# A change to a kernel

A Trainium2 kernel in Tile for eight cores. Each change is traced through the code before it is run; then its result is given, and at the end why.

## The inputs

From the reference program:

~~~python
kernel_name = 'mk_recurrent_d1_jaxref_r8_7c90e2'
~~~

The reference program's inputs, by name, type and shape, before any split over the cores:

~~~text
L0_attn_x: bfloat16 [4, 1024, 256]
L0_attn_q_w: bfloat16 [256, 256]
L0_attn_q_b: bfloat16 [256]
L0_attn_k_w: bfloat16 [256, 256]
L0_attn_k_b: bfloat16 [256]
L0_attn_v_w: bfloat16 [256, 256]
L0_attn_v_b: bfloat16 [256]
L0_attn_o_w: bfloat16 [256, 256]
L0_attn_o_b: bfloat16 [256]
L0_ffn_gate_w: bfloat16 [256, 8]
L0_ffn_fc1_w: bfloat16 [8, 256, 256]
L0_ffn_fc1_b: bfloat16 [8, 256]
L0_ffn_fc2_w: bfloat16 [8, 256, 256]
L0_ffn_fc2_b: bfloat16 [8, 256]
L0_ffn_alpha: bfloat16 [8]
~~~

## The kernel

This version passes the check below.

~~~python
from contextlib import ExitStack
import concourse.bass as bass
from concourse import mybir
F32 = mybir.dt.float32
BF16 = mybir.dt.bfloat16
U32 = mybir.dt.uint32
ACTF = mybir.ActivationFunctionType
ALU = mybir.AluOpType
ENG = mybir.EngineType
SHIFT = 38.0
EPS = 1e-5
def input_shard_spec():
    return {"L0_attn_x": (("core_a", "core_b"), None, None)}
def kernel(tc, ins, outs):
    nc = tc.nc
    out = outs[0]
    x = ins["L0_attn_x"]
    with ExitStack() as st:
        st.enter_context(nc.allow_low_precision(reason="bf16 operands, fp32 accumulation"))
        st.enter_context(nc.allow_non_contiguous_dma(reason="small bias loads"))
        sb = st.enter_context(tc.sbuf_pool(name="sb", bufs=1))
        wk = st.enter_context(tc.sbuf_pool(name="wk", bufs=2))
        pb = st.enter_context(tc.sbuf_pool(name="pb", bufs=3))
        big = st.enter_context(tc.psum_pool(name="big", bufs=3))
        sm = st.enter_context(tc.psum_pool(name="sm", bufs=1))
        dram = st.enter_context(tc.tile_pool(name="dr", bufs=1, space=bass.MemoryType.DRAM))
        st.enter_context(tc.manual_schedule(
            engines={ENG.PE, ENG.Activation, ENG.DVE, ENG.Pool}))
        xr = x[0].rearrange("(j p) d -> p j d", p=128)
        xa = sb.tile([128, 8, 256], BF16, name="xa")
        wnat = {n: sb.tile([128, 2, 256], BF16, name=f"w{n}n") for n in "qkvo"}
        qraw = sb.tile([1, 4, 4, 16], BF16, name="qraw")
        kraw = sb.tile([1, 4, 4, 16], BF16, name="kraw")
        vrow = sb.tile([1, 256], BF16, name="vrow")
        qrow = sb.tile([1, 4, 4, 32], BF16, name="qrow")
        krow = sb.tile([1, 4, 4, 32], BF16, name="krow")
        gwt = sb.tile([128, 2, 8], BF16, name="gwt")
        f1 = sb.tile([128, 8, 2, 256], BF16, name="f1")
        f2 = sb.tile([128, 8, 2, 256], BF16, name="f2")
        fb1 = sb.tile([128, 8, 2], BF16, name="fb1")
        alp = sb.tile([128, 8], BF16, name="alp")
        def load_x(eng, t):
            js = slice(2 * t, 2 * t + 2)
            eng.dma_start(out=xa[:, js, :], in_=xr[:, js, :])
        def load_w(eng, n):
            eng.dma_start(
                out=wnat[n][:],
                in_=ins[f"L0_attn_{n}_w"][:, :].rearrange("(c p) d -> p c d", p=128),
            )
        def load_f(eng, t_, n, e):
            eng.dma_start(
                out=t_[:, e : e + 4],
                in_=ins[f"L0_ffn_{n}_w"][e : e + 4].rearrange("e (c p) i -> p e c i", p=128),
            )
        load_x(nc.sync, 0)
        nc.scalar.dma_start(
            out=qraw[:], in_=ins["L0_attn_q_b"][:].rearrange("(o t g d) -> o t g d", o=1, t=4, g=4)
        )
        load_x(nc.sync, 1)
        nc.scalar.dma_start(
            out=kraw[:], in_=ins["L0_attn_k_b"][:].rearrange("(o t g d) -> o t g d", o=1, t=4, g=4)
        )
        load_w(nc.sync, "q")
        load_w(nc.scalar, "k")
        load_x(nc.sync, 2)
        load_x(nc.scalar, 3)
        load_w(nc.sync, "v")
        nc.scalar.dma_start(
            out=gwt[:], in_=ins["L0_ffn_gate_w"][:, :].rearrange("(c p) e -> p c e", p=128)
        )
        nc.scalar.dma_start(out=vrow[:], in_=ins["L0_attn_v_b"][:].partition_broadcast(1))
        every = sb.tile([128, 4, 8, 256], BF16, name="every")
        cc = st.enter_context(
            tc.collective(replica_groups=[list(range(8))], shared_outs=[every[:]], sems=3)
        )
        pid = nc.partition_id()
        h = pid % 2
        xo = sb.tile([128, 4, 256], BF16, name="xo")
        xor = x[0].rearrange("(t p h) d -> h p t d", t=4, p=128, h=2)
        nc.sync.dma_start(out=xo[:], in_=xor[bass.ds(h, 1)][0])
        load_f(nc.sync, f1, "fc1", 0)
        nc.sync.dma_start(
            out=fb1[:], in_=ins["L0_ffn_fc1_b"][:, :].rearrange("e (c p) -> p e c", p=128)
        )
        load_f(nc.sync, f1, "fc1", 4)
        nc.sync.dma_start(out=alp[:], in_=ins["L0_ffn_alpha"][:].partition_broadcast(128))
        load_w(nc.sync, "o")
        load_f(nc.sync, f2, "fc2", 0)
        load_f(nc.sync, f2, "fc2", 4)
        def iota(ap, pat, base=0, cm=0):
            nc.gpsimd.iota(ap, pat, base=base, channel_multiplier=cm,
                           allow_small_or_imprecise_dtypes=True)
        pidx = sb.tile([128, 1], F32, name="pidx")
        idc = sb.tile([128, 128], F32, name="idc")
        jlo = sb.tile([128, 128], F32, name="jlo")
        irow = sb.tile([1, 128], F32, name="irow")
        thr = sb.tile([128, 1], F32, name="thr")
        par = sb.tile([128, 8], F32, name="par")
        mhalf = sb.tile([128, 4], F32, name="mhalf")
        hsrc = sb.tile([128, 2], F32, name="hsrc")
        wqT = sb.tile([128, 2, 16, 32], BF16, name="wqT")
        wkT = sb.tile([128, 2, 16, 32], BF16, name="wkT")
        VA = sb.tile([128, 8, 16, 17], BF16, name="VA")
        ones = sb.tile([128, 128], BF16, name="ones")
        cmb = sb.tile([128, 4, 32], BF16, name="cmb")
        cT = sb.tile([128, 4, 128], BF16, name="cT")
        fb2 = sb.tile([128, 256], BF16, name="fb2")
        obr = sb.tile([128, 256], BF16, name="obr")
        PO = [sb.tile([128, 4, 4, 128], BF16, name=f"po{i}") for i in range(2)]
        one1 = sb.tile([1, 128], BF16, name="one1")
        e17r = sb.tile([1, 4, 32], BF16, name="e17r")
        e0r = sb.tile([1, 4, 32], BF16, name="e0r")
        ident = sb.tile([128, 128], BF16, name="ident")
        hv = sb.tile([128, 1], F32, name="hv")
        perm = sb.tile([128, 128], BF16, name="perm")
        jrow16 = sb.tile([1, 128], BF16, name="jrow16")
        irow16 = sb.tile([1, 128], BF16, name="irow16")
        mA = sb.tile([128, 2, 128], BF16, name="mA")
        mB = sb.tile([128, 2, 64], BF16, name="mB")
        iota(pidx[:], [[0, 1]], cm=1)
        iota(idc[:], [[1, 128]])
        iota(jlo[:, 0:64], [[2, 64]])
        iota(jlo[:, 64:128], [[2, 64]], base=1)
        nc.vector.memset(hsrc[:, 0:1], 0.0)
        nc.vector.memset(hsrc[:, 1:2], 1.0)
        nc.vector.memset(mhalf[:], -0.5)
        nc.vector.memset(qrow[:], 0.0)
        nc.vector.memset(krow[:], 0.0)
        nc.vector.memset(qrow[:, :, :, 0:1], 1.0)
        nc.vector.memset(krow[:, :, :, 17:18], 1.0)
        nc.vector.memset(wqT[:], 0.0)
        nc.vector.tensor_scalar(out=ident[:], in0=idc[:], scalar1=pidx[:], scalar2=None,
                                op0=ALU.is_equal)
        nc.gpsimd.memset(one1[:], 1.0)
        nc.gpsimd.memset(e17r[:], 0.0)
        nc.gpsimd.memset(e17r[:, :, 17:18], 1.0)
        nc.gpsimd.memset(e0r[:], 0.0)
        nc.gpsimd.memset(e0r[:, :, 0:1], -1.0)
        iota(irow[:], [[2, 128]])
        nc.gpsimd.memset(wkT[:], 0.0)
        def c_perm():
            nc.vector.tensor_copy(out=hv[:], in_=hsrc[:, bass.ds(h, 1)])
            nc.vector.tensor_scalar(out=jlo[:, 0:64], in0=jlo[:, 0:64], scalar1=hv[:],
                                    scalar2=None, op0=ALU.add)
            nc.vector.tensor_scalar(out=jlo[:, 64:128], in0=jlo[:, 64:128], scalar1=hv[:],
                                    scalar2=None, op0=ALU.subtract)
            nc.vector.tensor_scalar(out=perm[:], in0=jlo[:], scalar1=pidx[:], scalar2=None,
                                    op0=ALU.is_equal)
        def c_rows():
            nc.vector.tensor_copy(out=jrow16[:], in_=jlo[0:1, :])
            nc.vector.tensor_scalar(out=irow16[:], in0=irow[:], scalar1=hv[0:1, :], scalar2=None,
                                    op0=ALU.add)
            nc.vector.tensor_copy(out=qrow[:, :, :, 1:17], in_=qraw[:])
            nc.vector.tensor_scalar(out=krow[:, :, :, 1:17], in0=kraw[:], scalar1=0.25,
                                    scalar2=None, op0=ALU.mult)
        def mask_consts():
            for b in range(2):
                thb = sb.tile([128, 1], F32, name=f"thb{b}")
                nc.vector.tensor_scalar(out=thb[:], in0=thr[:], scalar1=2.0 * b, scalar2=hv[:],
                                        op0=ALU.add, op1=ALU.add)
                nc.vector.tensor_scalar(out=mB[:, b, :], in0=jlo[:, 0:64], scalar1=thb[:],
                                        scalar2=None, op0=ALU.is_equal)
                nc.vector.tensor_scalar(out=mA[:, b, :], in0=jlo[:], scalar1=thb[:],
                                        scalar2=-1.0e30, op0=ALU.is_gt, op1=ALU.mult)
        def pool1():
            for g in range(4):
                iota(thr[32 * g : 32 * g + 32, :], [[0, 1]], cm=4)
            nc.gpsimd.memset(VA[:, :, :, 0:1], 1.0)
        def pool2():
            nc.gpsimd.memset(PO[0][:, :, :, 0:64], 0.0)
            nc.gpsimd.memset(ones[:], 1.0)
            iota(par[:], [[1, 8]])
        def pool3():
            nc.gpsimd.memset(cmb[:], 0.0)
            nc.gpsimd.memset(cT[:], 0.0)
            nc.gpsimd.memset(fb2[:], 0.0)
            nc.gpsimd.dma_start(out=fb2[0:8, :], in_=ins["L0_ffn_fc2_b"][:, :])
            nc.gpsimd.memset(obr[:], 0.0)
            nc.gpsimd.dma_start(out=obr[0:1, :], in_=ins["L0_attn_o_b"][:].partition_broadcast(1))
            nc.gpsimd.memset(PO[1][:, :, :, 0:64], 0.0)
        CQ = sb.tile([128, 4, 128], F32, name="CQ")
        CK = sb.tile([128, 4, 128], F32, name="CK")
        def cq_ck():
            cp = big.tile([128, 2, 4, 128], F32, name="big", tag="big")
            for T in range(4):
                nc.tensor.matmul(out=cp[:, 0, T, :], lhsT=qrow[:, T].rearrange("o g d -> o (g d)"),
                                 rhs=one1[:], start=True, stop=False)
                nc.tensor.matmul(out=cp[:, 0, T, :], lhsT=e17r[:].rearrange("o g d -> o (g d)"),
                                 rhs=jrow16[:], start=False, stop=True)
                nc.tensor.matmul(out=cp[:, 1, T, :], lhsT=krow[:, T].rearrange("o g d -> o (g d)"),
                                 rhs=one1[:], start=True, stop=False)
                nc.tensor.matmul(out=cp[:, 1, T, :], lhsT=e0r[:].rearrange("o g d -> o (g d)"),
                                 rhs=irow16[:], start=False, stop=True)
            nc.scalar.activation(out=CQ[:], in_=cp[:, 0], func=ACTF.Copy)
            nc.scalar.activation(out=CK[:], in_=cp[:, 1], func=ACTF.Copy)
        wvT = sb.tile([128, 2, 256], BF16, name="wvT")
        woT = sb.tile([128, 2, 256], BF16, name="woT")
        def wtrans(n):
            tag = "mm" if n in "qv" else "oacc"
            ps = sm.tile([128, 2, 256], BF16, name=tag, tag=tag)
            for oc in range(2):
                for kc in range(2):
                    nc.tensor.transpose(
                        out=ps[:, kc, oc * 128 : (oc + 1) * 128],
                        in_=wnat[n][:, oc, kc * 128 : (kc + 1) * 128],
                        identity=ident[:],
                    )
            if n in "qk":
                nc.scalar.activation(
                    out=(wqT if n == "q" else wkT)[:, :, :, 1:17],
                    in_=ps[:].rearrange("p c (h d) -> p c h d", d=16),
                    func=ACTF.Copy, scale=1.0 if n == "q" else 0.25,
                )
            else:
                nc.scalar.activation(out=(wvT if n == "v" else woT)[:], in_=ps[:], func=ACTF.Copy)
        xn = sb.tile([128, 8, 256], BF16, name="xn")
        xnT = sb.tile([128, 2, 8, 128], BF16, name="xnT")
        QT = sb.tile([128, 4, 8, 128], BF16, name="QT")
        KT = sb.tile([128, 4, 4, 128], BF16, name="KT")
        lnb = {}
        def ln_stats(t):
            st6 = wk.tile([128, 2, 6], F32, name="st6")
            mv = wk.tile([128, 2, 2], F32, name="mv")
            rs = wk.tile([128, 2], F32, name="rs")
            for i in range(2):
                nc.vector.bn_stats(out=st6[:, i, :], in_=xa[:, 2 * t + i, :])
                nc.vector.bn_aggr(out=mv[:, i, :], in_=st6[:, i, :])
            nc.vector.tensor_scalar(out=rs[:], in0=mv[:, :, 1], scalar1=EPS, scalar2=None,
                                    op0=ALU.add)
            nc.gpsimd.tensor_tensor(out=rs[:], in0=rs[:], in1=mhalf[:, 0:2], op=ALU.pow)
            lnb[t] = (mv, rs)
        def ln_apply(t):
            mv, rs = lnb[t]
            for i in range(2):
                nc.vector.tensor_scalar(
                    out=xn[:, 2 * t + i, :], in0=xa[:, 2 * t + i, :], scalar1=mv[:, i, 0:1],
                    scalar2=rs[:, i : i + 1], op0=ALU.subtract, op1=ALU.mult,
                )
        def trans(t):
            ps = big.tile([128, 2, 2, 128], F32, name="big", tag="big")
            for kc in range(2):
                for i in range(2):
                    nc.tensor.matmul(
                        out=ps[:, kc, i, :], lhsT=xn[:, 2 * t + i, kc * 128 : (kc + 1) * 128],
                        rhs=perm[:], start=True, stop=True,
                    )
            nc.scalar.activation(out=xnT[:, :, 2 * t : 2 * t + 2, :], in_=ps[:], func=ACTF.Copy)
        qps = {}
        kvs = {}
        def q_mm(t):
            qp = qps[t] = big.tile([128, 4, 256], F32, name="big", tag="big")
            for T in range(4):
                for kc in range(2):
                    nc.tensor.matmul(
                        out=qp[:, T, :], lhsT=wqT[:, kc, 4 * T : 4 * T + 4, :],
                        rhs=xnT[:, kc, 2 * t : 2 * t + 2, :], start=kc == 0, stop=kc == 1,
                    )
        def q_ev(t):
            nc.vector.tensor_tensor(
                out=QT[:, :, 2 * t : 2 * t + 2, :],
                in0=qps[t][:].rearrange("p t (j c) -> p t j c", j=2),
                in1=CQ[:].unsqueeze(2).to_broadcast([128, 4, 2, 128]), op=ALU.add,
            )
        def kv_mm(t):
            kv = kvs[t] = big.tile([128, 2, 512], F32, name="big", tag="big")
            kp = kv[:, 0].rearrange("p (t c) -> p t c", t=4)
            for T in range(4):
                for kc in range(2):
                    nc.tensor.matmul(
                        out=kp[:, T, :], lhsT=wkT[:, kc, 4 * T : 4 * T + 4, :],
                        rhs=xnT[:, kc, 2 * t : 2 * t + 2, 0:64], start=kc == 0, stop=kc == 1,
                    )
            vp = kv[:, 1].rearrange("p (j c) -> p j c", j=2)
            for i in range(2):
                for kc in range(2):
                    nc.tensor.matmul(
                        out=vp[:, i, :], lhsT=xnT[:, kc, 2 * t + i, :], rhs=wvT[:, kc, :],
                        start=kc == 0, stop=False,
                    )
                nc.tensor.matmul(out=vp[:, i, :], lhsT=one1[:], rhs=vrow[:], start=False, stop=True)
        def k_ev(t):
            nc.vector.tensor_tensor(
                out=KT[:, :, t, :], in0=kvs[t][:, 0].rearrange("p (t c) -> p t c", t=4),
                in1=CK[:], op=ALU.add)
        def v_ev(t):
            nc.scalar.activation(
                out=VA[:, 2 * t : 2 * t + 2, :, 1:17],
                in_=kvs[t][:, 1].rearrange("p (j h d) -> p j h d", j=2, d=16), func=ACTF.Copy)
        xoT = sb.tile([128, 2, 512], BF16, name="xoT")
        G = sb.tile([128, 8, 512], BF16, name="G")
        fb1f = sb.tile([128, 8, 2], F32, name="fb1f")
        def router_pe():
            ps = big.tile([128, 2, 512], F32, name="big", tag="big")
            for kc in range(2):
                for J in range(8):
                    nc.tensor.matmul(
                        out=ps[:, kc, 64 * J : 64 * J + 64],
                        lhsT=xa[:, J, kc * 128 : (kc + 1) * 128], rhs=perm[:, 0:64],
                        start=True, stop=True)
            nc.scalar.activation(out=xoT[:], in_=ps[:], func=ACTF.Copy)
        def router_lg():
            lgp = sm.tile([128, 5, 8], F32, name="mm", tag="mm")
            for t in range(4):
                for kc in range(2):
                    nc.tensor.matmul(out=lgp[:, t, :], lhsT=xoT[:, kc, 128 * t : 128 * t + 128],
                                     rhs=gwt[:, kc, :], start=kc == 0, stop=kc == 1)
            for kc in range(2):
                nc.tensor.matmul(out=lgp[:, 4, :], lhsT=ones[:], rhs=gwt[:, kc, :],
                                 start=kc == 0, stop=kc == 1)
            return lgp
        def router_dve(lgp):
            nc.vector.tensor_copy(out=fb1f[:], in_=fb1[:])
            st2 = sb.tile([128, 4, 6], F32, name="st2")
            mv2 = sb.tile([128, 4, 2], F32, name="mv2")
            rs2 = sb.tile([128, 4], F32, name="rs2")
            for t in range(4):
                nc.vector.bn_stats(out=st2[:, t, :], in_=xo[:, t, :])
                nc.vector.bn_aggr(out=mv2[:, t, :], in_=st2[:, t, :])
            nc.vector.tensor_scalar(out=rs2[:], in0=mv2[:, :, 1], scalar1=EPS, scalar2=None,
                                    op0=ALU.add)
            nc.gpsimd.tensor_tensor(out=rs2[:], in0=rs2[:], in1=mhalf[:], op=ALU.pow)
            gs = sb.tile([128, 8], F32, name="gs")
            nc.vector.tensor_copy(out=gs[:], in_=lgp[:, 4, :])
            lg = sb.tile([128, 4, 8], F32, name="lg")
            nmg = sb.tile([128, 4, 8], F32, name="nmg")
            bc = [128, 4, 8]
            nc.vector.tensor_tensor(out=nmg[:], in0=gs[:].unsqueeze(1).to_broadcast(bc),
                                    in1=mv2[:, :, 0:1].to_broadcast(bc), op=ALU.mult)
            nc.vector.tensor_tensor(out=lg[:], in0=lgp[:, 0:4, :], in1=nmg[:], op=ALU.subtract)
            nc.vector.tensor_tensor(out=lg[:], in0=lg[:],
                                    in1=rs2[:].unsqueeze(2).to_broadcast(bc), op=ALU.mult)
            mx = sb.tile([128, 4, 8], F32, name="mx")
            mi = sb.tile([128, 4, 8], U32, name="mi")
            for t in range(4):
                nc.vector.max(out=mx[:, t, :], in_=lg[:, t, :])
                nc.vector.max_index(out=mi[:, t, :], in_max=mx[:, t, :], in_values=lg[:, t, :])
            mif = sb.tile([128, 4, 2], F32, name="mif")
            nc.vector.tensor_copy(out=mif[:], in_=mi[:, :, 0:2])
            dl = sb.tile([128, 4], F32, name="dl")
            ex = sb.tile([128, 4], F32, name="ex")
            w12 = sb.tile([128, 4, 2], F32, name="w12")
            nc.vector.tensor_tensor(out=dl[:], in0=mx[:, :, 1], in1=mx[:, :, 0], op=ALU.subtract)
            return lg, mif, dl, ex, w12, bc
        def router_exp(r):
            nc.scalar.activation(out=r[3][:], in_=r[2][:], func=ACTF.Exp)
        def router_dve2(r):
            lg, mif, dl, ex, w12, bc = r
            nc.vector.tensor_scalar(out=dl[:], in0=ex[:], scalar1=1.0, scalar2=None, op0=ALU.add)
            nc.vector.reciprocal(out=w12[:, :, 0], in_=dl[:])
            nc.vector.tensor_tensor(out=w12[:, :, 1], in0=ex[:], in1=w12[:, :, 0], op=ALU.mult)
            oh = sb.tile([128, 4, 2, 8], F32, name="oh")
            bc4 = [128, 4, 2, 8]
            nc.vector.tensor_tensor(
                out=oh[:], in0=par[:].unsqueeze(1).unsqueeze(1).to_broadcast(bc4),
                in1=mif[:].unsqueeze(3).to_broadcast(bc4), op=ALU.is_equal)
            nc.vector.tensor_tensor(out=oh[:], in0=oh[:],
                                    in1=w12[:].unsqueeze(3).to_broadcast(bc4), op=ALU.mult)
            nc.vector.tensor_tensor(out=lg[:], in0=oh[:, :, 0, :], in1=oh[:, :, 1, :], op=ALU.add)
            nc.vector.tensor_tensor(out=cmb[:, :, 0:8], in0=lg[:],
                                    in1=alp[:].unsqueeze(1).to_broadcast(bc), op=ALU.mult)
        def router_out():
            cps = sm.tile([32, 4, 128], BF16, name="mm", tag="mm")
            for t in range(4):
                nc.tensor.transpose(out=cps[:, t, :], in_=cmb[:, t, :], identity=ident[:])
            nc.vector.tensor_copy(out=cT[0:32], in_=cps[:])
            cd = dram.tile([8, 512], BF16, name="cd")
            nc.sync.dma_start(out=cd[:], in_=cT[0:8].rearrange("p t c -> p (t c)"))
            for e in range(0, 8, 4):
                nc.sync.dma_start(out=G[:, e : e + 4], in_=cd[e : e + 4, :].partition_broadcast(128))
        hT = sb.tile([128, 8, 2, 512], BF16, name="hT")
        def ffn1(e):
            hp = big.tile([128, 2, 512], F32, name="big", tag="big")
            for ic in range(2):
                for kc in range(2):
                    nc.tensor.matmul(
                        out=hp[:, ic, :], lhsT=f1[:, e, kc, ic * 128 : (ic + 1) * 128],
                        rhs=xnT[:, kc, :, 0:64], start=kc == 0, stop=kc == 1,
                    )
            for ic in range(2):
                nc.scalar.activation(out=hT[:, e, ic, :], in_=hp[:, ic, :], func=ACTF.Gelu,
                                     bias=fb1f[:, e, ic : ic + 1])
            nc.vector.tensor_tensor(
                out=hT[:, e], in0=hT[:, e], in1=G[:, e].unsqueeze(1).to_broadcast([128, 2, 512]),
                op=ALU.mult)
        gt = sb.tile([128, 4, 256], F32, name="gt")
        def ffn2(a):
            box = {}
            def first(i):
                if i == 0:
                    box["fp"] = sm.tile([128, 2, 256], F32, name="mm", tag="mm")
                nc.tensor.matmul(out=box["fp"][:, i, :], lhsT=cT[:, 2 * a + i, :], rhs=fb2[:],
                                 start=i == 0, stop=False, skip_group_check=True)
            def mid(i, e, ic):
                c = 128 * (2 * a + i)
                nc.tensor.matmul(
                    out=box["fp"][:, i, :], lhsT=hT[:, e, ic, c : c + 128], rhs=f2[:, e, ic, :],
                    start=False, stop=e == 7 and ic == 1, skip_group_check=True)
            def last():
                th = wk.tile([128, 2, 256], F32, name="th")
                nc.scalar.activation(out=th[:], in_=box["fp"][:], func=ACTF.Tanh, scale=0.5)
                nc.vector.scalar_tensor_tensor(out=gt[:, 2 * a : 2 * a + 2, :], in0=th[:],
                                               scalar=1.0, in1=box["fp"][:], op0=ALU.add,
                                               op1=ALU.mult)
            l = [lambda i=i: first(i) for i in range(2)]
            for e in range(8):
                for ic in range(2):
                    for i in range(2):
                        l.append(lambda i=i, e=e, ic=ic: mid(i, e, ic))
            l.append(last)
            return l
        oaccs = {}
        Ps = {}
        aTs = {}
        def qk_exp(t, J):
            imm = float(128 * J - 256 * t) - SHIFT
            odd = J == 2 * t + 1
            w = 64 if odd else 128
            lo = 128 - w
            P = PO[t % 2] if odd else pb.tile([128, 4, 4, 128], BF16, name="P")
            Ps[t, J] = P
            for gp in range(2):
                s = big.tile([128, 2, 512], F32, name="big", tag="big")
                for T in range(4):
                    for g2 in range(2):
                        g = 2 * gp + g2
                        nc.tensor.matmul(
                            out=s[:, g2, T * w : T * w + w],
                            lhsT=QT[32 * g : 32 * g + 32, T, J, :],
                            rhs=KT[32 * g : 32 * g + 32, T, t, lo:128],
                            start=T == 0, stop=T == 3 and J < 2 * t,
                            tile_position=(32 * g, 0), skip_group_check=True,
                        )
                if J >= 2 * t:
                    for b in range(2):
                        for g2 in range(2):
                            g = 2 * gp + g2
                            nc.tensor.matmul(
                                out=s[:, g2, 0 : 4 * w].rearrange(
                                    "p (t c) -> p t c", t=4)[:, :, 0:64],
                                lhsT=mA[32 * g : 32 * g + 32, b, :],
                                rhs=mB[32 * g : 32 * g + 32, b, :].unsqueeze(1).to_broadcast(
                                    [32, 4, 64]),
                                start=False, stop=b == 1,
                                tile_position=(32 * g, 0), skip_group_check=True,
                            )
                nc.scalar.activation(
                    out=P[:, 2 * gp : 2 * gp + 2, :, lo:128],
                    in_=s[:, :, 0 : 4 * w].rearrange("p g (t c) -> p g t c", t=4),
                    func=ACTF.Exp, bias=imm)
        def pv(t, J):
            if J == 0:
                oaccs[t] = sm.tile([128, 16, 17], F32, name="oacc", tag="oacc")
            P = Ps.pop((t, J))
            for T in range(4):
                for g in range(4):
                    hd = 4 * T + g
                    nc.tensor.matmul(
                        out=oaccs[t][:, hd, :], lhsT=P[:, g, T, :], rhs=VA[:, J, hd, :],
                        start=J == 0 and hd == 0, stop=J == 2 * t + 1, skip_group_check=True)
        def norm(t):
            oacc = oaccs[t]
            rc = wk.tile([128, 16, 1], F32, name="rc")
            nc.vector.reciprocal(out=rc[:], in_=oacc[:, :, 0:1])
            at = wk.tile([128, 16, 16], BF16, name="at")
            nc.vector.tensor_tensor(out=at[:], in0=oacc[:, :, 1:17],
                                    in1=rc[:].to_broadcast([128, 16, 16]), op=ALU.mult)
            return at
        def trans_o(t, at):
            aps = sm.tile([128, 2, 128], BF16, name="mm", tag="mm")
            atf = at[:].rearrange("p h d -> p (h d)")
            for kc in range(2):
                nc.tensor.transpose(out=aps[:, kc, :], in_=atf[:, kc * 128 : (kc + 1) * 128],
                                    identity=ident[:])
            aTs[t] = sb.tile([128, 2, 128], BF16, name=f"aT{t}")
            nc.vector.tensor_copy(out=aTs[t][:], in_=aps[:])
        def final(t, n, k):
            sp = sm.tile([128, n, 256], F32, name="mm", tag="mm")
            for i in range(n):
                nc.tensor.matmul(out=sp[:, i, :], lhsT=ones[:], rhs=obr[:], start=i == 0,
                                 stop=False, skip_group_check=True)
                for kc in range(2):
                    nc.tensor.matmul(out=sp[:, i, :], lhsT=aTs[t + i][:, kc, :], rhs=woT[:, kc, :],
                                     start=False, stop=kc == 1, skip_group_check=True)
            ts = slice(t, t + n)
            v = wk.tile([128, n, 256], F32, name="v")
            nc.vector.scalar_tensor_tensor(out=v[:], in0=gt[:, ts, :], scalar=0.5, in1=sp[:],
                                           op0=ALU.mult, op1=ALU.mult)
            ot = sb.tile([128, n, 256], BF16, name=f"ot{t}")
            nc.vector.tensor_tensor(out=ot[:], in0=v[:], in1=xo[:, ts, :], op=ALU.add)
            ev = every[:, ts] if n == 1 else every[:, ts].rearrange("p t r d -> p r t d")
            src = ot[:, 0, :] if n == 1 else ot[:]
            inc = 0
            for i in range(n):
                inc += cc.remote_dma_broadcast_einops(
                    every[:, t + i], ot[:, i, :], remote_sem=cc.sems[k],
                    repeat="R p f -> S p R f")
            cc.wait_inc(cc.sems[k], inc, acquire=[every[:, ts]])
            orr = out[:, :, :].rearrange("b (t p h) d -> t p b (h d)", t=4, p=128, h=2)
            for i in range(n):
                nc.sync.dma_start(
                    out=orr[t + i], in_=every[:, t + i].rearrange("p (b h) d -> p b (h d)", h=2))
        c_perm()
        wtrans("q")
        ln_stats(0)
        c_rows()
        cq_ck()
        wtrans("k")
        pool1()
        ln_stats(1)
        ln_apply(0)
        trans(0)
        ln_stats(2)
        wtrans("v")
        pool2()
        q_mm(0)
        ln_apply(1)
        router_pe()
        kv_mm(0)
        mask_consts()
        trans(1)
        q_ev(0)
        v_ev(0)
        ln_stats(3)
        q_mm(1)
        k_ev(0)
        ln_apply(2)
        qk_exp(0, 0)
        kv_mm(1)
        q_ev(1)
        trans(2)
        ln_apply(3)
        qk_exp(0, 1)
        k_ev(1)
        v_ev(1)
        lgp = router_lg()
        pool3()
        pv(0, 0)
        q_mm(2)
        rr = router_dve(lgp)
        qk_exp(1, 0)
        q_ev(2)
        kv_mm(2)
        trans(3)
        pv(0, 1)
        qk_exp(1, 1)
        k_ev(2)
        v_ev(2)
        at = norm(0)
        router_exp(rr)
        router_dve2(rr)
        pv(1, 0)
        q_mm(3)
        router_out()
        qk_exp(1, 2)
        q_ev(3)
        pv(1, 1)
        trans_o(0, at)
        kv_mm(3)
        qk_exp(1, 3)
        k_ev(3)
        v_ev(3)
        pv(1, 2)
        ffn1(0)
        pv(1, 3)
        at = norm(1)
        ffn1(1)
        ffn1(2)
        trans_o(1, at)
        wtrans("o")
        for e in range(3, 8):
            ffn1(e)
        units = [(2, J) for J in range(6)] + [(3, J) for J in range(8)]
        fa, fb = ffn2(0), ffn2(1)
        prev = None
        for k, (t, J) in enumerate(units):
            qk_exp(t, J)
            if prev is not None:
                pv(*prev)
                if prev == (2, 5):
                    at = norm(2)
            for _ in range(9):
                if k < 4 and fa:
                    fa.pop(0)()
                elif 8 <= k < 13 and fb:
                    fb.pop(0)()
            if k == 5:
                final(0, 2, 0)
            if k == 7:
                trans_o(2, at)
            if k == 13:
                final(2, 1, 1)
            prev = (t, J)
        pv(*prev)
        at = norm(3)
        trans_o(3, at)
        final(3, 1, 2)
~~~

## The check

Each version is built for the chip and then run in the instruction-level simulator with its race detector on. The run must end, and the outputs must be finite and agree with the reference within bounds. A version can fail by a data race, a semaphore race, a deadlock, NaN or inf, wrong values, a read of memory that it has not written, or a refusal by the build. The simulator fills memory that was never written with NaN and refuses most reads of bytes that still belong to an earlier tile. Tile gives a tile its slot at its first write; tiles of one tag take their slots in the order in which the code first writes them, while other ready work may be reordered; a deadlock over slots is found when the kernel is built.

## Change 1, to the kernel above

~~~diff
--- before.py
+++ after.py
@@ -121,6 +121,8 @@
         iota(idc[:], [[1, 128]])
         iota(jlo[:, 0:64], [[2, 64]])
         iota(jlo[:, 64:128], [[2, 64]], base=1)
+        warmt = sb.tile([128, 512], BF16, name="warmt")
+        nc.vector.memset(warmt[:], 0.0)
         nc.vector.memset(hsrc[:, 0:1], 0.0)
         nc.vector.memset(hsrc[:, 1:2], 1.0)
         nc.vector.memset(mhalf[:], -0.5)
@@ -286,6 +288,11 @@
             nc.scalar.activation(
                 out=VA[:, 2 * t : 2 * t + 2, :, 1:17],
                 in_=kvs[t][:, 1].rearrange("p (j h d) -> p j h d", j=2, d=16), func=ACTF.Copy)
+        def warm(n):
+            wp = big.tile([128, 2, 512], F32, name="big", tag="big")
+            for i in range(n):
+                nc.tensor.matmul(out=wp[:, 0, :], lhsT=warmt[:, 0:128], rhs=warmt[:],
+                                 start=True, stop=True)
         xoT = sb.tile([128, 2, 512], BF16, name="xoT")
         G = sb.tile([128, 8, 512], BF16, name="G")
         fb1f = sb.tile([128, 8, 2], F32, name="fb1f")
@@ -324,9 +331,12 @@
             lg = sb.tile([128, 4, 8], F32, name="lg")
             nmg = sb.tile([128, 4, 8], F32, name="nmg")
             bc = [128, 4, 8]
-            nc.vector.tensor_tensor(out=nmg[:], in0=gs[:].unsqueeze(1).to_broadcast(bc),
+            nc.gpsimd.tensor_tensor(out=nmg[:], in0=gs[:].unsqueeze(1).to_broadcast(bc),
                                     in1=mv2[:, :, 0:1].to_broadcast(bc), op=ALU.mult)
             nc.vector.tensor_tensor(out=lg[:], in0=lgp[:, 0:4, :], in1=nmg[:], op=ALU.subtract)
+            return lg, rs2, bc
+        def router_dve1(r):
+            lg, rs2, bc = r
             nc.vector.tensor_tensor(out=lg[:], in0=lg[:],
                                     in1=rs2[:].unsqueeze(2).to_broadcast(bc), op=ALU.mult)
             mx = sb.tile([128, 4, 8], F32, name="mx")
@@ -339,24 +349,24 @@
             dl = sb.tile([128, 4], F32, name="dl")
             ex = sb.tile([128, 4], F32, name="ex")
             w12 = sb.tile([128, 4, 2], F32, name="w12")
-            nc.vector.tensor_tensor(out=dl[:], in0=mx[:, :, 1], in1=mx[:, :, 0], op=ALU.subtract)
-            return lg, mif, dl, ex, w12, bc
-        def router_exp(r):
-            nc.scalar.activation(out=r[3][:], in_=r[2][:], func=ACTF.Exp)
-        def router_dve2(r):
-            lg, mif, dl, ex, w12, bc = r
-            nc.vector.tensor_scalar(out=dl[:], in0=ex[:], scalar1=1.0, scalar2=None, op0=ALU.add)
-            nc.vector.reciprocal(out=w12[:, :, 0], in_=dl[:])
-            nc.vector.tensor_tensor(out=w12[:, :, 1], in0=ex[:], in1=w12[:, :, 0], op=ALU.mult)
+            nc.gpsimd.tensor_tensor(out=dl[:], in0=mx[:, :, 1], in1=mx[:, :, 0], op=ALU.subtract)
             oh = sb.tile([128, 4, 2, 8], F32, name="oh")
             bc4 = [128, 4, 2, 8]
             nc.vector.tensor_tensor(
                 out=oh[:], in0=par[:].unsqueeze(1).unsqueeze(1).to_broadcast(bc4),
                 in1=mif[:].unsqueeze(3).to_broadcast(bc4), op=ALU.is_equal)
-            nc.vector.tensor_tensor(out=oh[:], in0=oh[:],
+            return lg, oh, dl, ex, w12, bc, bc4
+        def router_exp(r):
+            nc.scalar.activation(out=r[3][:], in_=r[2][:], func=ACTF.Exp)
+        def router_dve2(r):
+            lg, oh, dl, ex, w12, bc, bc4 = r
+            nc.gpsimd.tensor_scalar(out=dl[:], in0=ex[:], scalar1=1.0, scalar2=None, op0=ALU.add)
+            nc.vector.reciprocal(out=w12[:, :, 0], in_=dl[:])
+            nc.gpsimd.tensor_tensor(out=w12[:, :, 1], in0=ex[:], in1=w12[:, :, 0], op=ALU.mult)
+            nc.gpsimd.tensor_tensor(out=oh[:], in0=oh[:],
                                     in1=w12[:].unsqueeze(3).to_broadcast(bc4), op=ALU.mult)
-            nc.vector.tensor_tensor(out=lg[:], in0=oh[:, :, 0, :], in1=oh[:, :, 1, :], op=ALU.add)
-            nc.vector.tensor_tensor(out=cmb[:, :, 0:8], in0=lg[:],
+            nc.gpsimd.tensor_tensor(out=lg[:], in0=oh[:, :, 0, :], in1=oh[:, :, 1, :], op=ALU.add)
+            nc.gpsimd.tensor_tensor(out=cmb[:, :, 0:8], in0=lg[:],
                                     in1=alp[:].unsqueeze(1).to_broadcast(bc), op=ALU.mult)
         def router_out():
             cps = sm.tile([32, 4, 128], BF16, name="mm", tag="mm")
@@ -379,6 +389,7 @@
             for ic in range(2):
                 nc.scalar.activation(out=hT[:, e, ic, :], in_=hp[:, ic, :], func=ACTF.Gelu,
                                      bias=fb1f[:, e, ic : ic + 1])
+        def hmul(e):
             nc.vector.tensor_tensor(
                 out=hT[:, e], in0=hT[:, e], in1=G[:, e].unsqueeze(1).to_broadcast([128, 2, 512]),
                 op=ALU.mult)
@@ -499,76 +510,84 @@
             for i in range(n):
                 nc.sync.dma_start(
                     out=orr[t + i], in_=every[:, t + i].rearrange("p (b h) d -> p b (h d)", h=2))
+        warm(7)
         c_perm()
         wtrans("q")
         ln_stats(0)
         c_rows()
+        wtrans("k")
         cq_ck()
-        wtrans("k")
         pool1()
         ln_stats(1)
         ln_apply(0)
+        wtrans("v")
         trans(0)
         ln_stats(2)
-        wtrans("v")
-        pool2()
+        ln_apply(1)
         q_mm(0)
-        ln_apply(1)
         router_pe()
         kv_mm(0)
-        mask_consts()
         trans(1)
         q_ev(0)
+        k_ev(0)
         v_ev(0)
+        pool2()
         ln_stats(3)
+        ln_apply(2)
         q_mm(1)
-        k_ev(0)
-        ln_apply(2)
+        kv_mm(1)
+        trans(2)
+        mask_consts()
+        q_ev(1)
+        ln_apply(3)
         qk_exp(0, 0)
-        kv_mm(1)
-        q_ev(1)
-        trans(2)
-        ln_apply(3)
-        qk_exp(0, 1)
         k_ev(1)
         v_ev(1)
+        q_mm(2)
+        trans(3)
         lgp = router_lg()
+        qk_exp(0, 1)
         pool3()
+        kv_mm(2)
+        q_ev(2)
+        rr = router_dve(lgp)
+        k_ev(2)
         pv(0, 0)
-        q_mm(2)
-        rr = router_dve(lgp)
         qk_exp(1, 0)
-        q_ev(2)
-        kv_mm(2)
-        trans(3)
+        v_ev(2)
+        q_mm(3)
         pv(0, 1)
         qk_exp(1, 1)
-        k_ev(2)
-        v_ev(2)
         at = norm(0)
+        q_ev(3)
+        rr = router_dve1(rr)
+        kv_mm(3)
+        pv(1, 0)
+        qk_exp(1, 2)
         router_exp(rr)
-        router_dve2(rr)
-        pv(1, 0)
-        q_mm(3)
-        router_out()
-        qk_exp(1, 2)
-        q_ev(3)
-        pv(1, 1)
-        trans_o(0, at)
-        kv_mm(3)
-        qk_exp(1, 3)
         k_ev(3)
         v_ev(3)
+        trans_o(0, at)
+        pv(1, 1)
+        qk_exp(1, 3)
+        router_dve2(rr)
+        ffn1(0)
         pv(1, 2)
-        ffn1(0)
+        ffn1(1)
+        router_out()
         pv(1, 3)
         at = norm(1)
-        ffn1(1)
         ffn1(2)
+        ffn1(3)
         trans_o(1, at)
+        ffn1(4)
         wtrans("o")
-        for e in range(3, 8):
+        hmul(0)
+        for e in range(5, 8):
             ffn1(e)
+            hmul(e - 4)
+        for e in range(4, 8):
+            hmul(e)
         units = [(2, J) for J in range(6)] + [(3, J) for J in range(8)]
         fa, fb = ffn2(0), ffn2(1)
         prev = None
~~~

### Trace

1. The diff, hunk by hunk.
 - New `warmt` [128,512] BF16 (1 KiB per partition, pool `sb`), with a DVE memset.
 - New `warm(n)`: a `big` tile `wp`, n matmuls into `wp[:, 0, :]`, no reader.
 - `router_dve` is cut in two: the first half returns `lg, rs2, bc`, and the new `router_dve1` takes them. `nmg` moves to Pool.
 - `dl`, the `ex + 1` add, `w12[:, :, 1]`, the `oh` product, the `lg` sum and the `cmb` product move to Pool. The first `oh` (is_equal) moves into `router_dve1`.
 - `ffn1` loses its multiply by `G`, which becomes `hmul(e)`.
 - The call list up to `units` is reordered: tags `big` (3 slots), `mm` and `oacc` (1 each), `P` (3), and `st6`, `mv`, `rs`, `at`, `rc` (2 each).

2. `warm(7)`. `nc.vector.memset(warmt[:], 0.0)` is emitted before the call and writes every column that `lhsT=warmt[:, 0:128]` and `rhs=warmt[:]` read. The output is 512 fp32 = 2 KiB, one bank, within the limit the Trainium skill states for one matmul. Seven writes with `start=True` go to the same bank from one engine, and the skill says matmuls complete in program order. Does a tile with no reader ever free its slot? Its accessors are the seven matmuls alone, so its release depends on them only. Growth is 1 KiB; the large tiles (`every` 16 KiB, `hT` 16, `f1`, `f2`, `QT`, `G`, the two `PO` together 8 each) leave ample room.

3. Tuples. `rr = router_dve(lgp)` gives three items, and `lg, rs2, bc = r` takes three. `rr = router_dve1(rr)` gives `lg, oh, dl, ex, w12, bc, bc4`. `router_exp` uses `r[3]` = `ex` and `r[2]` = `dl`, both correct. `router_dve2` unpacks seven in the same order. `router_dve1` uses no `gs`, `mv2` or `lgp`. Every name resolves.

4. Pool operands. Pool cannot touch PSUM. `nmg` reads `gs` and `mv2`, both `sb` tiles; `lgp` is still read by `nc.vector.tensor_copy(out=gs[:], in_=lgp[:, 4, :])` and the `lg` subtract on DVE. `dl` reads `mx`; the rest read `ex`, `w12`, `oh`, `lg`, `alp`, all SBUF. Shapes keep at most three free dims. The ops are add, subtract and mult on fp32, with a bf16 output and `alp` in the last. No integer occurs here, so no integer exactness limit applies.

5. Pool order. The warning that consecutive Pool instructions are no barrier between Q7 cores concerns reads of partitions another core wrote. Every moved op reads the partition it writes. The chain crosses engines: Pool `dl` → ACT Exp → Pool add → DVE reciprocal → Pool mult → Pool `oh` → Pool `lg` → Pool `cmb` → PE transpose. Each link is a tracked tile access. `cmb` and `cT` are zeroed in `pool3()`, before `router_dve2` and `router_out`. `par` and `ones` come from `pool2()`, before `router_lg` and `router_dve1`.

6. Could the fixed engine order close a cycle? Data edges run forward in program text, so only slot reuse can point backward. The test: at each new tile, are all uses of some earlier slot holder already issued?

7. `big`, first trips. `warm` takes one, `cq_ck` one (evacuated inside), `trans(0)` one (evacuated). Then `q_mm(0)` is live, `router_pe` evacuates inside, and `kv_mm(0)` is live. `trans(1)` needs a third: live are q0 and kv0, and the `router_pe` slot is free. Then `q_ev(0)`, `k_ev(0)`, `v_ev(0)` release both.

8. `big`, middle. `q_mm(1)`, `kv_mm(1)` are live and `trans(2)` takes the third; `q_ev(1)` frees q1. `qk_exp(0, 0)` takes two `s` tiles with kv1 still live. If slots rotated strictly, the second `s` would land on kv1, whose `v_ev(1)` stands behind the `s` exponential on ACT: a cycle. The passing code had that shape too: `kv_mm(1)`, `trans(2)`, then both `s` tiles of `qk_exp(0, 1)` before `k_ev(1)`, which by rotation lands its second `s` on kv1. Slots come from a free pool, so the new order needs only 1 live + 2 evacuated = 3.

9. `big`, later. After `k_ev(1)`, `v_ev(1)`: `q_mm(2)` live, `trans(3)` evacuated, `qk_exp(0, 1)` two, `kv_mm(2)` live, making q2 and kv2. `q_ev(2)` and `k_ev(2)` follow; `qk_exp(1, 0)` runs with only kv2 live. `v_ev(2)`, `q_mm(3)`, `qk_exp(1, 1)` with q3 live, `q_ev(3)`, `kv_mm(3)`, `qk_exp(1, 2)` with kv3 live, then `k_ev(3)`, `v_ev(3)`. `ffn1` evacuates inside. At most two are live when a single-tile user arrives, and one when `qk_exp` does.

10. `mm` and `oacc`. `mm`: q weights, v weights, `lgp` from `router_lg` to the `lg` subtract in `router_dve`, `trans_o(0)`, `cps`, `trans_o(1)`; no `mm` tile is first written between `router_lg` and `router_dve`. `oacc`: k weights, t=0 from `pv(0, 0)` to `norm(0)`, then t=1 at `pv(1, 0)` which follows `norm(0)`, then `wtrans("o")` after `norm(1)`, then t=2. All holders finish first.

11. SBUF rings. `mv`/`rs`: stats 0, 1; `ln_apply(0)` before `ln_stats(2)`; `ln_apply(1)` before `ln_stats(3)`. `P`: (0,0), (1,0), (1,1), (1,2) are the first four; (0,0) is consumed by `pv(0, 0)` before `qk_exp(1, 0)`. `at`: `trans_o(0, at)` stands before `at = norm(1)`, so the Python name still holds t=0.

12. Reads before writes in the new order. `mask_consts` follows `pool1` (`thr`) and `c_perm` (`hv`), and precedes `qk_exp(0, 0)`. `wtrans("k")` follows the `wkT` memset; `q_mm(0)` and `kv_mm(0)` follow `wtrans("q")`, `wtrans("k")`, `wtrans("v")`. `k_ev(0)` follows `cq_ck`. `q_mm(2)`, `kv_mm(2)` follow `trans(2)`; `q_mm(3)` follows `trans(3)`, which follows `ln_apply(3)`. `PO[0]` is zeroed by `pool2` before `qk_exp(0, 1)`, `PO[1]` by `pool3` before `qk_exp(1, 3)`. `pv(1, 2)` needs VA J=2 from `v_ev(1)`, issued. `fb1f` is written in `router_dve`, before `ffn1(0)`.

13. Is each expert scaled exactly once? `hmul(0)`; the loop e=5,6,7 gives `hmul(1)`, `hmul(2)`, `hmul(3)`; the last loop gives 4 to 7. That is eight calls, each after its `ffn1`, all after `router_out` wrote `G`, and all before the first `mid` of `ffn2`, which is popped inside `units`.

14. PSUM banks shared by engines: `k_ev` reads bank 0 of kv on DVE and `v_ev` bank 1 on ACT, and matmuls precede both by tracked dependence. No new pair shares a bank unordered.

15. Weighing: no fault stands. The riskiest new access is `qk_exp(0, 0)` taking two `big` slots while kv1 waits for `v_ev(1)`; `q_ev(1)`, issued just before, closes it by leaving two slots free. Next is the Pool router chain, closed by SBUF-only operands. The forecast is that the version passes.

Verdict before the run: it passes the check (chance of passing: 88 in 100).

### Result

The version passed the check.

## Why change 1 passed

A near version read memory that it had not written, or went out of bounds:

~~~text
concourse.bass_interp.WorkerFailure: Worker process crashed during simulation: 1 (exit code 1), 2 (exit code 1), 3 (exit code 1), 4 (exit code 1), 5 (exit code 1), 6 (exit code 1), 7 (exit code 1), 8 (exit code 1)
Worker 1 raised RuntimeError: Attempt to read data for sbuf tensor G_218 (id: 61) accessed memory that's uninitialized
(The other workers' errors are in this exception's `raised`, and on stderr.)
~~~

From that version to this one:

~~~diff
--- before.py
+++ after.py
@@ -390,4 +390,5 @@
                 nc.scalar.activation(out=hT[:, e, ic, :], in_=hp[:, ic, :], func=ACTF.Gelu,
                                      bias=fb1f[:, e, ic : ic + 1])
+        def hmul(e):
             nc.vector.tensor_tensor(
                 out=hT[:, e], in0=hT[:, e], in1=G[:, e].unsqueeze(1).to_broadcast([128, 2, 512]),
@@ -582,6 +583,10 @@
         ffn1(4)
         wtrans("o")
+        hmul(0)
         for e in range(5, 8):
             ffn1(e)
+            hmul(e - 4)
+        for e in range(4, 8):
+            hmul(e)
         units = [(2, J) for J in range(6)] + [(3, J) for J in range(8)]
         fa, fb = ffn2(0), ffn2(1)
~~~

The easiest place to break was the read of `G`. The change issues `ffn1(0)` and `ffn1(1)` before `router_out()`, whose `nc.sync.dma_start(out=G[:, e : e + 4], ...)` is the only writer of `G`. The first kernel had `router_out()` before `ffn1(0)`, so the multiply by `G` could stand inside `ffn1`. Here `def hmul(e):` takes it out, and the first call, `hmul(0)`, comes after `router_out()` and `ffn1(4)`. Then `hmul(e - 4)` covers 1 to 3 and the last loop 4 to 7, so each of the eight slices is scaled once, before the `ffn2` matmuls read `hT`.

The near version lacks exactly those lines: its `ffn1` still multiplies by `G`. Its message, "accessed memory that's uninitialized" for `G_218`, fits the multiply of `ffn1(0)`; the message names the tensor and not the instruction, so that call is likely.

The rule comes from the code and the message: a dependence orders a read only behind a write issued before it, so a later DMA into `G` cannot serve an earlier read. The GELU half of `ffn1` reads only `f1`, `xnT` and `fb1f`, all written by then, so it may run early.

On a chip. No chip run of this version is shown, and a pass in the simulator leaves that open.

The trace in hindsight. Step 13 decided it: it counts eight `hmul` calls, "all after `router_out` wrote `G`", and before the first `mid`. It does not say that `ffn1(0)` and `ffn1(1)` now precede `router_out()`, which is why the split is needed, and step 15 ranks `qk_exp(0, 0)` as the riskiest access instead. The pass settles step 8's doubt for this build: two `s` tiles are taken while kv1 is unread, and no deadlock was found. The pass also shows that the reader-less tile of `warm(7)` blocks nothing in the build.

To carry over. When a reorder issues a helper ahead of the routine that fills one of its inputs, check each read inside the helper against the place of its first writer in issue order, and check that any part split off is still called once per index before its consumer.
